# A change to a kernel

A Trainium2 kernel in raw Bass. Each change is traced through the code before it is run; then its result is given, and at the end why.

## The inputs

The reference program's inputs, by name, type and shape:

~~~text
x: float32 [6250, 256]
src: int32 [100000]
dst: int32 [100000]
edge_attr_64: float32 [100000, 64]
L0_gnn_Wq: float32 [256, 256]
L0_gnn_bq: float32 [256]
L0_gnn_Wk: float32 [256, 256]
L0_gnn_bk: float32 [256]
L0_gnn_Wv: float32 [256, 256]
L0_gnn_bv: float32 [256]
L0_gnn_We: float32 [256, 64]
L0_gnn_Wskip: float32 [256, 256]
L0_gnn_bskip: float32 [256]
L0_mix_Wq: float32 [256, 256]
L0_mix_bq: float32 [256]
L0_mix_Wk: float32 [256, 256]
L0_mix_bk: float32 [256]
L0_mix_Wv: float32 [256, 256]
L0_mix_bv: float32 [256]
L0_mix_Wo: float32 [256, 256]
L0_mix_bo: float32 [256]
L0_mix_W1: float32 [256, 1024]
L0_mix_b1: float32 [1024]
L0_mix_W2: float32 [1024, 256]
L0_mix_b2: float32 [256]
L0_mix_ln1_g: float32 [256]
L0_mix_ln1_b: float32 [256]
L0_mix_ln2_g: float32 [256]
L0_mix_ln2_b: float32 [256]
L0_ffn_Wr: float32 [256, 8]
L0_ffn_br: float32 [8]
L0_ffn_W1: float32 [8, 256, 256]
L0_ffn_b1: float32 [8, 256]
L0_ffn_g1: float32 [8, 256]
L0_ffn_be1: float32 [8, 256]
L0_ffn_m1: float32 [8, 256]
L0_ffn_v1: float32 [8, 256]
L0_ffn_W2: float32 [8, 256, 256]
L0_ffn_b2: float32 [8, 256]
L0_ffn_g2: float32 [8, 256]
L0_ffn_be2: float32 [8, 256]
L0_ffn_m2: float32 [8, 256]
L0_ffn_v2: float32 [8, 256]
L0_ffn_Wo: float32 [8, 256, 256]
L0_ffn_bo: float32 [8, 256]
~~~

## The kernel

This version passes the check below. Parts that the changes do not touch are left out, as marked.

~~~python
from contextlib import ExitStack
import numpy as np
import concourse.bass as bass
from concourse import mybir
F32 = mybir.dt.float32
I32 = mybir.dt.int32
F32R = mybir.dt.float32r
ALU = mybir.AluOpType
ACT = mybir.ActivationFunctionType
AX = mybir.AxisListType.X
N, E_, D, ED = 6250, 100000, 256, 64
H, C = 8, 32
T = 125
NT, ET = N // T, E_ // T
BN = 2 * T
NB = N // BN
FF = 1024
NX = 8
LN_EPS, BN_EPS, Z_EPS, S_EPS = 1e-5, 1e-3, 1e-6, 1e-16
EP, E2 = ET // 2, 2 * T
SB = 18
STEPS = NB * SB
SU = 6
SI = STEPS // SU
assert STEPS >= EP + NT - 1 and SB % SU == 0
RK, R, RA = 9, 6, 3
CH = 16
CE = E_ // CH
CT = ET // CH
RW = H + 2
PV = D + H
LAGD = 3
LAGQ = 4
LAGP = 2
LAG = 2
KV = 128 + H // 2
LAGS = 4
WALK = STEPS + LAGQ + SU
BIG = 1.0e30
SCALE = float(C) ** -0.5
R_GNN, R_MKV, R_BO, R_B2, R_G1, R_E1, R_G2, R_E2, R_BR = 0, 1024, 1536, 1792, 2048, 2304, 2560, 2816, 3072
ROWS = 3080
C_BQ, C_B1, C_G1, C_E1, C_FF = 0, 2, 10, 12, 14
COLS = C_FF + 10 * 16
def wait(eng, sem, value):
    if isinstance(value, int) and value <= 0:
        return
    eng.wait_ge(sem, value)
class Order:
    def __init__(self, eng, sem):
        self.eng, self.sem, self.n = eng, sem, 0
    def __call__(self, ins):
        self.n += 1
        ins.then_inc(self.sem, 1)
        self.eng.wait_ge(self.sem, self.n)
    def reset(self):
        self.eng.sem_clear(self.sem)
        self.n = 0
def build(nc, a, out):
    ctx = ExitStack()
    with ctx:
        def sb(name, shape, dt=F32):
            return ctx.enter_context(nc.sbuf_tensor(name, shape, dt))
        def sem(name):
            return ctx.enter_context(nc.semaphore(name))
        def dram(name, shape, dt=F32):
            return nc.dram_tensor(name, shape, dt).ap()
# ... lines 68 to 74 left out
        with early:
            weights = early.enter_context(nc.sbuf_tensor("weights", [128, 12288], F32))
            region_r = early.enter_context(nc.sbuf_tensor("region_r", [128, ET * (RW + 2) + ROWS], F32))
            region_s = early.enter_context(nc.sbuf_tensor("region_s", [128, 11400], F32))
# ... lines 79 to 107 left out
        ksum = sb("ksum", [128, 2])
# ... lines 109 to 193 left out
        fh = carve(None, 2, 2, BN)
        fh1h, fh1l, fh2h, fh2l = (parts_h[:, i] for i in range(4))
        fw = carve(None, 2, 2, NX, parts=T)
        fwt = carve(None, 2, BN, parts=NX)
        fyb = carve(None, 2, 2, D, parts=T)
        psum = ctx.enter_context(nc.psum_tensor("psum", [128, 8, 512], F32))
# ... lines 200 to 233 left out
        f_in = [sem(f"f_in{u}") for u in range(2)]
        f_xn, f_t, f_tc, f_lg, f_sm, f_ex, f_w = sem("f_xn"), sem("f_t"), sem("f_tc"), sem("f_lg"), sem("f_sm"), sem("f_ex"), sem("f_w")
        f_wt, f_wtc, f_h1, f_r1, f_h2, f_r2, f_y, f_ya = (
            sem("f_wt"), sem("f_wtc"), sem("f_h1"), sem("f_r1"), sem("f_h2"), sem("f_r2"), sem("f_y"), sem("f_ya"))
        f_bo, f_bo_done, f_outr = sem("f_bo"), sem("f_bo_done"), sem("f_outr")
        f_wh, f_wl, f_xh, f_r1h, f_r2h = sem("f_wh"), sem("f_wl"), sem("f_xh"), sem("f_r1h"), sem("f_r2h")
        f_stored = [sem(f"f_stored{u}") for u in range(2)]
        CONST_A, CONST_B = 16 * 6, 16 * 9
        block = ctx.enter_context(nc.Block())
        def node_rows(t_expr, k=1):
            return bass.ds(t_expr * T, k * T)
        def tile_pair(ref, place):
            return ref[:, bass.ds(place, 2, CH), :]
        def twice(eng, n, body, order=()):
            body(0, 0)
            body(1, 1)
            for o in order:
                o.reset()
            with eng.Fori(1, n // 2) as it:
                body(it * 2, 0)
                body(it * 2 + 1, 1)
                for o in order:
                    o.reset()
            if n % 2:
                body(n - 1, 0)
                for o in order:
                    o.reset()
        @block.sync
        def _(sp):
# ... lines 263 to 281 left out
            def store_a(t, u):
                sp.wait_ge(xnt_ready, t + 1)
                sp.wait_ge(xnb_ready, t + 1)
                sp.dma_start(xn_d[node_rows(t), :], xnb[:, u, :]).then_inc(a_stored[u], 16)
                sp.dma_start(xnt_d[:, :, node_rows(t)].rearrange("c p n -> p c n"), xnt[:, u]).then_inc(a_stored[u], 16)
                sp.wait_ge(gnn_out, t + 1)
                for i, tab in enumerate((k_tab, v_tab)):
                    sp.dma_start(tab[node_rows(t), :], kv[:, u, i * D:(i + 1) * D]).then_inc(a_stored[u], 16)
                sp.dma_start(skip_d[node_rows(t), :], skp[:, u, :]).then_inc(a_stored[u], 16)
# ... lines 291 to 304 left out
            def load_mix(b, u):
                wait(sp, m_x1, b - 1)
                sp.dma_start(mxt[:, u], xnt_d[:, :, bass.ds(b * BN, BN)].rearrange("c p n -> p c n")).then_inc(m_in[u], 16)
                sp.dma_start(mxn[:, u], xn_d[bass.ds(b * BN, BN), :].rearrange("(t p) d -> p t d", p=T)).then_inc(m_in[u], 16)
            def load_skip(b):
                wait(sp, m_outr, b)
                sp.dma_start(mres[:, :, :], skip_d[bass.ds(b * BN, BN), :].rearrange("(t p) d -> p t d", p=T)).then_inc(m_res_in, 16)
# ... lines 312 to 315 left out
            def load_dst(k, ra, reg):
                i = sp.snap(reg, min_val=0, max_val=EP - 1)
                wait(sp, hott_ready, k - RA + 1)
                sp.dma_start(dstb[:, ra, :], dst_all[bass.ds(i * E2, E2)].partition_broadcast(T)).then_inc(dstb_in[ra], 16)
            def b_body(b, u):
                load_mix(b, u)
                for s in range(SB):
# ... lines 323 to 328 left out
                    sp.dma_start(att_b[:, ra, :], a["attr_p"][:, bass.ds(i * T, T)]).then_inc(att_in[ra], 16)
                    if s >= LAGD or not (isinstance(b, int) and b == 0):
                        load_dst(k - LAGD, ra, late[s % SU])
                    if s == 0 and not (isinstance(b, int) and b < 2):
                        load_skip(b - 2)
                    if s == 11 and not (isinstance(b, int) and b < 2):
                        store_mix(b - 2)
            def store_mix(b):
                sp.wait_ge(m_outr, b + 1)
                sp.dma_start(res_d[bass.ds(b * BN, BN), :].rearrange("(t p) d -> p t d", p=T), mout[:, :, :]).then_inc(m_stored, 16)
            with nc.allow_non_contiguous_dma(reason="one row to every partition"):
                twice(sp, NB, b_body)
                sp.load(late, walk[0:1, 0, STEPS:STEPS + SU])
                for s in range(LAGD):
                    load_dst(STEPS - LAGD + s, s % RA, late[s])
            for b in (NB - 2, NB - 1):
                load_skip(b)
                store_mix(b)
            sp.wait_ge(score_done, STEPS)
            for i, name in enumerate(("w_x1", "w_x2", "w_xo")):
                sp.dma_start(wx[i].rearrange("p e c n -> p (e c) n"),
                             a[name].rearrange("(k p) n -> p k n", p=128)).then_inc(c_ff, 16)
            sp.wait_ge(m_stored, 16 * NB)
            dst_flat = a["dst"].rearrange("(c n) -> c n", c=CH)
            with nc.allow_non_contiguous_dma(reason="replicates dst over the heads"):
# ... lines 354 to 365 left out
            def d_body(it):
                sp.load(regs, walk[0:1, 0, bass.ds(it * SU + LAGD, SU)])
                for s in range(SU):
                    k, ra = it * SU + s, s % RA
                    i = sp.snap(regs[s], min_val=0, max_val=EP - 1)
                    wait(sp, ev_done, k - RA + 1)
                    sp.dma_start(att_d[:, ra, :], a["attr_p"][:, bass.ds(i * T, T)]).then_inc(attv_in[ra], 16)
# ... lines 373 to 375 left out
            sp.wait_ge(acc_done, STEPS)
            def load_res(b, u):
                if not (isinstance(b, int) and b < 2):
                    sp.wait_ge(f_xn, b - 1)
                sp.dma_start(fres[:, u], res_d[bass.ds(b * BN, BN), :].rearrange("(t p) d -> p t d", p=T)).then_inc(f_in[u], 16)
            def store_out(b, u):
                sp.wait_ge(f_outr, b + 1)
                sp.dma_start(out[bass.ds(b * BN, BN), :].rearrange("(t p) d -> p t d", p=T), fyb[:, u]).then_inc(f_stored[u], 16)
            load_res(0, 0)
            load_res(1, 1)
            def e_body(b, u):
                store_out(b, u)
                load_res(b + 2, u)
            e_body(0, 0)
            e_body(1, 1)
            with sp.Fori(1, (NB - 2) // 2) as it:
                e_body(it * 2, 0)
                e_body(it * 2 + 1, 1)
            e_body(NB - 3, 0)
            store_out(NB - 2, 1)
            store_out(NB - 1, 0)
            sp.wait_ge(f_stored[0], 16 * ((NB + 1) // 2))
            sp.wait_ge(f_stored[1], 16 * (NB // 2))
        @block.gpsimd
        def _(pool):
            pool.dma_start(wz[:, :], a["dst_last"].broadcast_to((SI, EP))).then_inc(last_in, 16)
            nc.gpsimd.iota(wi[:, :], [[T, EP]], base=0, channel_multiplier=0).then_inc(walk_steps, 1)
            nc.gpsimd.iota(walk_k[:, 0:SU], [[T, SU]], base=0, channel_multiplier=T * SU).then_inc(walk_steps, 1)
            nc.gpsimd.iota(walk_k[:, SU:2 * SU], [[1, SU]], base=0, channel_multiplier=SU).then_inc(walk_steps, 1)
            nc.gpsimd.iota(node_i[:, :], [[0, 1]], base=0, channel_multiplier=1).then_inc(walk_steps, 1)
            pool.dma_start(src_t[:, :], a["src_t"]).then_inc(c_walk, 16)
            pool.dma_start(dst_t[:, :], a["dst_t"]).then_inc(c_walk, 16)
            pool.wait_ge(skip_row_ready, 1)
            def a_body(t, u):
                pool.wait_ge(xn_ready, t + 1)
                if not (isinstance(t, int) and t < 2):
                    pool.wait_ge(a_stored[u], (t - u) * 40)
                nc.gpsimd.tensor_tensor(xnb[:, u, :], xn[:, u, :], rows[:, R_BO:R_BO + D], ALU.add)
                x_t = x_all[:, bass.ds(t, 1), :].rearrange("p o d -> p (o d)")
                nc.gpsimd.tensor_tensor(x_t, x_t, skip_row, ALU.add).then_inc(xnb_ready, 1)
            twice(pool, NT, a_body)
            for u in range(2):
                pool.wait_ge(a_stored[u], 16 * 5 * (NT // 2))
            def b_body(b):
                for s in range(SB):
                    k, r = b * SB + s, s % RK
                    pool.wait_ge(e_copied, k + 1)
                    pool.sem_inc(gather_go, 1)
                    for w in range(2):
                        nc.gpsimd.indirect_dma_start(
                            kg[r][:, w, :], None, k_tab, bass.IndirectOffsetOnAxis(idx[:, r, w:w + 1], 0), compute_op=ALU.add
                        ).then_inc(gathered[r], 16)
            b_body(0)
            with pool.Fori(1, NB) as b:
                b_body(b)
            def d_body(it):
                for s in range(SU):
                    pool.wait_ge(meta_ready, it * SU + s + 1)
                    pool.sem_inc(gather_go, 1)
                    for w in range(2):
                        nc.gpsimd.indirect_dma_start(
                            vg[:, s, w, :], None, v_tab,
                            bass.IndirectOffsetOnAxis(pv[:, s, w, D + H + 1:D + RW].bitcast(I32), 0), compute_op=ALU.add
                        ).then_inc(v_in[s], 16)
            d_body(0)
            with pool.Fori(1, SI) as it:
                d_body(it)
        @block.tensor
        def _(pe):
# ... lines 445 to 449 left out
            def turn(t, u):
                pe.wait_ge(xn_ready, t + 1)
                wait(pe, xnt_ready, t - 1)
                for c in range(2):
                    last = tr(psum[:, u, c * T:(c + 1) * T], xn[:, u, c * 128:(c + 1) * 128], ident[0:T, 0:T])
                last.then_inc(xn_turned, 1)
            def state(t, u):
                pe.wait_ge(kphi_ready, t + 1)
                for c in range(2):
                    last = mm(psum[:, 6 + c, 0:129], kphi[:, u, c * 128:(c + 1) * 128], vone[:, u, c, :],
                              start=False, stop=False)
                last.then_inc(state_done, 1)
            def a_body(t, u, first=False, last_tile=False):
                pe.wait_ge(xnt_ready, t + 1)
                for half, (read, done) in enumerate(((sq_read, sq_done), (gnn_out, kv_done))):
# ... lines 465 to 468 left out
                    last.then_inc(done, 1)
                if not last_tile:
                    turn(t + 1, 1 - u)
                wait(pe, kphi_ready, t - 1)
                for c in range(2):
                    last = mm(psum[0:T, 4 + u, :], xnt[:, u, c, :], wmkv[:, c, :], start=(c == 0), stop=(c == 1))
                last.then_inc(mkv_done, 1)
                if not first:
                    state(t - 1, 1 - u)
            turn(0, 0)
# ... lines 479 to 491 left out
            def eproj(k, s, turn_of, sets, att, there, done, copied):
                pe.wait_ge(there[s % RA], turn_of * 16)
                wait(pe, copied, k - sets + 1)
                for w in range(2):
                    last = mm(psum[0:T, s % sets * 2 + w, 0:D], att[:, s % RA, :],
                              we[:, w, :], start=True, stop=True)
                last.then_inc(done, 1)
            def qprod(k, s, reg):
                j = pe.snap(reg, min_val=0, max_val=NT - 1)
                pe.wait_ge(hott_ready, k + 1)
                wait(pe, mult_done, k - 1)
                for w in range(2):
                    last = mm(psum[0:T, 2 + s % 2, w * D:(w + 1) * D], hott[:, s % 2, w * T:(w + 1) * T],
                              q_all[:, bass.ds(j, 1), :].rearrange("p o d -> p (o d)"), start=True, stop=True)
                last.then_inc(q_done, 1)
            def mix(b, u, g):
                kind = g[0]
                if kind == "q":
                    o = g[1]
                    if o == 0:
                        pe.wait_ge(m_in[u], (b // 2 + 1) * 32 if isinstance(b, int) else (b - u) * 16 + 32)
                        wait(pe, m_x1, b)
                    for c in range(2):
# ... lines 515 to 544 left out
                elif kind == "up":
# ... lines 546 to 549 left out
                    if n == 2:
                        wait(pe, m_y_read, b)
                    if o == 0 and pair >= 2:
                        pe.wait_ge(m_hr, b * 4 + pair - 1)
                    for c in range(2):
                        last = mm(psum[:, 5 + pair % 2, o * BN:(o + 1) * BN], wm1[:, c, n * 128:(n + 1) * 128], mx1t[:, c, :],
                                  start=(c == 0), stop=(c == 1))
                    if o == 1:
                        last.then_inc(m_h, 1)
                elif kind == "down":
                    if g[1] == 0:
                        pe.wait_ge(m_hr, b * 4 + 4)
# ... lines 562 to 573 left out
            def b_body(b, u):
                for s in range(SB):
                    k = b * SB + s
                    if s % SU == 0:
                        pe.load(regs, walk[0:1, 1, bass.ds(k, SU)])
                    eproj(k, s, b * (SB // RA) + s // RA + 1, 1, att_b, att_in, e_done, e_copied)
                    if s >= LAGQ or not (isinstance(b, int) and b == 0):
                        qprod(k - LAGQ, s, regs[s % SU])
                    if s in late_at and not (isinstance(b, int) and b == 0):
                        mix(b - 1, 1 - u, late_at[s])
                    if s in mix_at:
                        mix(b, u, mix_at[s])
            twice(pe, NB, b_body)
            pe.load(regs, walk[0:1, 1, STEPS:STEPS + SU])
            for s in range(LAGQ):
                qprod(STEPS - LAGQ + s, s, regs[s])
            for g in late_at.values():
                mix(NB - 1, 0, g)
            pe.wait_ge(score_done, STEPS)
            for bt in range(CT):
# ... lines 594 to 602 left out
            def sums(k, s):
                pe.wait_ge(pv_ready, k + 1)
                bank = psum[0:T, 4 + s % 2, 0:PV]
                wait(pe, acc_done, k - 1)
                for w in range(2):
                    last = mm(bank, hot[:, s % RA, w, :], pv[:, s, w, 0:PV], start=(w == 0), stop=(w == 1))
                last.then_inc(sum_done, 1)
            def d_body(it):
                for s in range(SU):
                    k = it * SU + s
                    eproj(k, s, it * (SU // RA) + s // RA + 1, 2, att_d, attv_in, ev_done, meta_ready)
                    if s >= LAGS or not (isinstance(it, int) and it == 0):
                        sums(k - LAGS, (s - LAGS) % SU)
            d_body(0)
# ... lines 617 to 621 left out
            pe.wait_ge(acc_done, STEPS)
            def prelude(b, u):
                pe.wait_ge(f_xn, b + 1)
                wait(pe, f_tc, b)
                for t in range(2):
                    for c in range(2):
                        last = tr(psum[:, 6, c * BN + t * T:c * BN + (t + 1) * T], fxn[:, t, c * 128:(c + 1) * 128], ident[0:T, 0:T])
                last.then_inc(f_t, 1)
            def mm3(to, lhs, rhs, start, stop):
                mm(to, lhs[0], rhs[0], start=start, stop=False)
                mm(to, lhs[0], rhs[1], start=False, stop=False)
                return mm(to, lhs[1], rhs[0], start=False, stop=stop)
            def split_weights(b, e, i):
                if isinstance(b, int) and b == 0:
                    pe.wait_ge(f_wl, 1 + e * 3 + i + 1)
            def layer1(b, u, e):
                n = b * NX + e
                wait(pe, f_r1h, n - 1)
                split_weights(b, e, 0)
                for o in range(2):
                    for c in range(2):
                        last = mm3(psum[:, e % 2, o * BN:(o + 1) * BN], [w[0][:, e, c, o * 128:(o + 1) * 128] for w in (wxh, wxl)],
                                   [x[:, u, c, :] for x in (fxh, fxl)], c == 0, c == 1)
                last.then_inc(f_h1, 1)
            def layer2(b, u, e):
                n = b * NX + e
                pe.wait_ge(f_r1, n + 1)
                wait(pe, f_r2h, n - 1)
                split_weights(b, e, 1)
                for o in range(2):
                    for c in range(2):
                        last = mm3(psum[:, 2 + e % 2, o * BN:(o + 1) * BN], [w[1][:, e, c, o * 128:(o + 1) * 128] for w in (wxh, wxl)],
                                   [x[:, e % 2, c, :] for x in (fh1h, fh1l)], c == 0, c == 1)
                last.then_inc(f_h2, 1)
            def layer3(b, u, e):
                n = b * NX + e
                pe.wait_ge(f_r2, n + 1)
                wait(pe, f_ya, n - 1)
                split_weights(b, e, 2)
                for t in range(2):
                    for c in range(2):
                        last = mm3(psum[0:T, 4 + e % 2, t * D:(t + 1) * D], [x[:, e % 2, c, t * T:(t + 1) * T] for x in (fh2h, fh2l)],
                                   [w[2][:, e, c, :] for w in (wxh, wxl)], c == 0, c == 1)
                last.then_inc(f_y, 1)
            def router(b, u):
                pe.wait_ge(f_tc, b + 1)
                wait(pe, f_bo, b)
                if isinstance(b, int) and b == 0:
                    pe.wait_ge(f_wl, 1)
                for t in range(2):
                    for c in range(2):
                        last = mm3(psum[0:T, 7, t * NX:(t + 1) * NX], [x[:, u, c, t * T:(t + 1) * T] for x in (fxh, fxl)],
                                   [wr_h[:, c, :], wr_l[:, c, :]], c == 0, c == 1)
                last.then_inc(f_lg, 1)
            def weights_t(b, u):
                pe.wait_ge(f_w, b + 1)
                for t in range(2):
                    last = tr(psum[0:NX, 7, 256 + t * T:256 + (t + 1) * T], fw[:, u, t, :], ident[0:T, 0:T])
                last.then_inc(f_wt, 1)
            def bias_out(b, u):
                pe.wait_ge(f_wtc, b + 1)
                for t in range(2):
                    last = mm(psum[0:T, 7, t * D:(t + 1) * D], fwt[:, u, t * T:(t + 1) * T], bo_e[:, :], start=True, stop=True)
                last.then_inc(f_bo_done, 1)
            def e_body(b, u, last_block=False):
                router(b, u)
                for e in range(NX + 2):
                    if e < NX:
                        layer1(b, u, e)
                    if 1 <= e <= NX:
                        layer2(b, u, e - 1)
                    if e == 2:
                        bias_out(b, u)
                    if e >= 2:
                        layer3(b, u, e - 2)
                    if e == 1:
                        weights_t(b, u)
                    if e == 7 and not last_block:
                        prelude(b + 1, 1 - u)
            prelude(0, 0)
            e_body(0, 0)
            e_body(1, 1)
            with pe.Fori(1, NB // 2) as it:
                e_body(it * 2, 0)
                e_body(it * 2 + 1, 1)
            e_body(NB - 1, 0, last_block=True)
        @block.scalar
        def _(act):
            copy, fn = nc.scalar.copy, nc.scalar.activation
            order = Order(act, act_o)
            def a_body(t, u):
                act.wait_ge(xn_turned, t + 1)
                wait(act, mkv_done, t - 1)
                if not (isinstance(t, int) and t < 2):
                    act.wait_ge(a_stored[u], (t - u) * 40)
                copy(xnt[:, u].rearrange("p c n -> p (c n)"), psum[:, u, 0:2 * T]).then_inc(xnt_ready, 1)
                if not (isinstance(t, int) and t == 0):
                    phi_k(t - 1, 1 - u)
            def phi_k(t, u):
                act.wait_ge(kt_ready, t + 1)
                wait(act, kphi_ready, t - 1)
                fn(krelu[:, u, :], kt[:, u, :], ACT.Relu)
                fn(kexp[:, u, :], kt[:, u, :], ACT.Exp).then_inc(kexp_ready, 1)
# ... lines 725 to 732 left out
            def start_edges(k, s, reg):
                i = act.snap(reg, min_val=0, max_val=EP - 1)
                wait(act, red_done, k - RK + 1)
                copy(idx[:, s % RK, :], src_t[:, bass.ds(i * 2, 2)])
                act.wait_ge(e_done, k + 1)
                copy(kg[s % RK], psum[0:T, 0:2, 0:D]).then_inc(e_copied, 1)
            def one_hot(k, s, turn_of):
                act.wait_ge(dstb_in[s % RA], turn_of * 16)
                wait(act, q_done, k - 1)
                order(fn(hott[:, s % 2, :], dstb[:, s % RA, :], ACT.Abs, bias=jneg[:, bass.ds(k, 1)]))
                fn(hott[:, s % 2, :], hott[:, s % 2, :], ACT.Relu, bias=1.0, scale=-1.0).then_inc(hott_ready, 1)
            def mix(b, g):
                if g == "phi":
# ... lines 746 to 749 left out
                    last.then_inc(m_exp, 1)
                elif g == "turn":
                    act.wait_ge(m_att, b + 1)
                    copy(mat[:, :, :].rearrange("p c n -> p (c n)"), psum[:, 4, 0:2 * BN]).then_inc(m_at, 1)
                elif g == "turn1":
                    act.wait_ge(m_t, b + 1)
                    for c in range(2):
                        last = fn(mx1t[:, c, :], psum[:, 4, c * BN:(c + 1) * BN], ACT.Identity,
                                  scale=cols[:, C_G1 + c:C_G1 + c + 1], bias=cols[:, C_E1 + c:C_E1 + c + 1])
                    last.then_inc(m_tc, 1)
                else:
                    pair = g
                    act.wait_ge(m_h, b * 4 + pair + 1)
# ... lines 763 to 768 left out
            def b_body(b, u):
                for s in range(SB):
                    k = b * SB + s
                    if s % SU == 0:
                        act.load(regs, walk[0:1, 0, bass.ds(k + LAGD, SU)])
                    start_edges(k, s, regs[s % SU])
                    if s >= LAGD or not (isinstance(b, int) and b == 0):
                        one_hot(k - LAGD, (s - LAGD) % SB, b * (SB // RA) + s // RA)
                    if s in mix_at:
                        mix(b, mix_at[s])
                    if s in late_at and not (isinstance(b, int) and b == 0):
                        mix(b - 1, late_at[s])
            twice(act, NB, b_body, (order,))
            for s in range(LAGD):
                one_hot(STEPS - LAGD + s, SB - LAGD + s, STEPS // RA)
            for g in late_at.values():
                mix(NB - 1, g)
            order.reset()
            act.wait_ge(score_done, STEPS)
# ... lines 788 to 798 left out
            def d_body(it):
                act.load(regs, walk[0:1, 2, bass.ds(it * SU + LAGP, SU)])
                for s in range(SU):
                    k = it * SU + s
                    place = act.snap(regs[s], min_val=0, max_val=ET - CH - 1)
                    wait(act, sum_done, k - R + 1)
                    copy(pv[:, s, :, D:D + RW], tile_pair(rec, place))
                    act.wait_ge(ev_done, k + 1)
                    copy(vg[:, s, :, :], psum[0:T, s % 2 * 2:s % 2 * 2 + 2, 0:D]).then_inc(meta_ready, 1)
            d_body(0)
            with act.Fori(1, SI) as it:
                d_body(it)
            act.wait_ge(acc_done, STEPS)
            def turned_x(b, u):
                act.wait_ge(f_t, b + 1)
                if not (isinstance(b, int) and b < 2):
                    act.wait_ge(f_h1, (b - 1) * NX)
                copy(fxh[:, u].rearrange("p c n -> p (c n)"), psum[:, 6, 0:2 * BN]).then_inc(f_xh, 1)
            def upper_weights(e):
                for i in range(3):
                    copy(wxh[i][:, e].rearrange("p c n -> p (c n)"), wx[i][:, e].rearrange("p c n -> p (c n)")).then_inc(f_wh, 1)
            def relu(done, used, low, ready, bk, to, layer, b, e):
                n = b * NX + e
                act.wait_ge(done, n + 1)
                wait(act, low, n)
                for o in range(2):
                    col = e * 2 + o
                    last = fn(fh[:, layer, o, :], psum[:, bk + e % 2, o * BN:(o + 1) * BN], ACT.Relu,
                              bias=bns[:, layer, 1, col:col + 1], scale=bns[:, layer, 0, col:col + 1])
                order(last)
                wait(act, used, n - 1)
                copy(to[:, e % 2].rearrange("p c n -> p (c n)"), fh[:, layer].rearrange("p c n -> p (c n)")).then_inc(ready, 1)
            def e_body(b, u, last_block=False):
                for e in range(NX + 1):
                    if isinstance(b, int) and b == 0 and e < NX - 2:
                        upper_weights(e + 2)
                    if e < NX:
                        relu(f_h1, f_h2, f_r1, f_r1h, 0, fh1h, 0, b, e)
                    if e == 0:
                        act.wait_ge(f_sm, b + 1)
                        fn(fsm[:, u, 0:16], fsm[:, u, 0:16], ACT.Exp).then_inc(f_ex, 1)
                    if e >= 1:
                        relu(f_h2, f_y, f_r2, f_r2h, 2, fh2h, 1, b, e - 1)
                    if e == 1:
                        act.wait_ge(f_wt, b + 1)
                        copy(fwt[:, u, :], psum[0:NX, 7, 256:256 + BN]).then_inc(f_wtc, 1)
                    if e == 7 and not last_block:
                        turned_x(b + 1, 1 - u)
            act.wait_ge(c_ff, 48)
            copy(wr_h[:, :, :], wr[:, :, :]).then_inc(f_wh, 1)
            upper_weights(0)
            upper_weights(1)
            act.wait_ge(bn_ready, 2)
            turned_x(0, 0)
            e_body(0, 0)
            e_body(1, 1)
            order.reset()
            with act.Fori(1, NB // 2) as it:
                e_body(it * 2, 0)
                e_body(it * 2 + 1, 1)
                order.reset()
            e_body(NB - 1, 0, last_block=True)
        @block.vector
        def _(dve):
            tt, ts, stt = nc.vector.tensor_tensor, nc.vector.tensor_scalar, nc.vector.scalar_tensor_tensor
            order = Order(dve, dve_o)
            def signal(ins, sem, value):
                ins.then_inc(sem, 1)
                dve.wait_ge(sem, value)
            def root_start(x, eps, y):
                order(ts(x, x, eps, None, ALU.add))
                order(ts(y.bitcast(I32), x.bitcast(I32), 1, None, ALU.logical_shift_right))
                order(ts(y.bitcast(I32), y.bitcast(I32), -1.0, float(0x5F3759DF), ALU.mult, ALU.add))
            def root_step(x, y, t):
                order(stt(t, y, 0.5, y, ALU.mult, ALU.mult))
                order(tt(t, t, x, ALU.mult))
                order(stt(y, t, 1.5, y, ALU.subtract, ALU.mult, reverse0=True))
            def rsqrt(x, eps, y, t):
                root_start(x, eps, y)
                for _ in range(3):
                    root_step(x, y, t)
            var, root, scratch = stats[:, :, 7:8], stats[:, :, 8:9], stats[:, :, 9:10]
            def norm_stats(x):
                for t in range(2):
                    i = nc.vector.bn_stats(stats[:, t, 0:6], x[:, t, :])
                order(i)
                for t in range(2):
                    i = nc.vector.bn_aggr(stats[:, t, 6:8], stats[:, t, 0:6])
                order(i)
            def norm_apply(x, to):
                for t in range(2):
                    i = ts(to[:, t, :], x[:, t, :], stats[:, t, 6:7], stats[:, t, 8:9], ALU.subtract, ALU.mult)
                return i
            def norm2(x, to):
                norm_stats(x)
                rsqrt(var, LN_EPS, root, scratch)
                return norm_apply(x, to)
            def row2(at):
                return rows[:, at:at + D].unsqueeze(1).broadcast_to((T, 2, D))
            nc.vector.memset(we[:, :, :].rearrange("p w d -> p (w d)"), 0.0).then_inc(we_zero, 1)
            nc.vector.memset(zero, 0.0)
# ... lines 900 to 922 left out
            def ln(t, u):
                wait(dve, xn_turned, t - 1)
                wait(dve, xnb_ready, t - 1)
                one, st = bass.ds(t, 1), xstat[:, bass.ds(t, 1), :].rearrange("p o k -> p (o k)")
                ts(xn[:, u, :], x_all[:, one, :].rearrange("p o d -> p (o d)"), st[:, 0:1], st[:, 2:3],
                   ALU.subtract, ALU.mult).then_inc(xn_ready, 1)
            def phi_k(t, u):
                dve.wait_ge(kexp_ready, t + 1)
                wait(dve, state_done, t - 1)
                stt(kphi[:, u, :], kexp[:, u, :], 1.0, krelu[:, u, :], ALU.min, ALU.add).then_inc(kphi_ready, 1)
            def tables(t, u):
                dve.wait_ge(sq_done, t + 1)
                dve.wait_ge(xnb_ready, t + 1)
                if not (isinstance(t, int) and t < 2):
                    dve.wait_ge(a_stored[u], (t - u) * 40)
                x_t = x_all[:, bass.ds(t, 1), :].rearrange("p o d -> p (o d)")
# ... lines 939 to 947 left out
            def a_body(t, u, last_tile=False):
                if not last_tile:
                    ln(t + 1, 1 - u)
                if not (isinstance(t, int) and t == 0):
                    phi_k(t - 1, 1 - u)
                tables(t, u)
# ... lines 954 to 989 left out
            def multiply(k, s, turn_of):
                dve.wait_ge(gathered[s % RK], turn_of * 32)
                dve.wait_ge(q_done, k + 1)
                flat = kg[s % RK].rearrange("p w d -> p (w d)")
                tt(flat, flat, psum[0:T, 2 + s % 2, :], ALU.mult).then_inc(mult_done, 1)
            def total(k, s):
                dve.wait_ge(mult_done, k + 1)
                wait(dve, score_done, k - 2)
                nc.vector.tensor_reduce(part[:, s % 3, :], kg[s % RK].rearrange("p w (h c) -> p (w h) c", c=C),
                                        AX, ALU.add).then_inc(red_done, 1)
            def keep(k, s, reg):
                to = tile_pair(score_rows, dve.snap(reg, min_val=0, max_val=ET - CH - 1))
                dve.wait_ge(red_done, k + 1)
                wait(dve, score_done, k)
                tt(to, to, part[:, s % 3, :].rearrange("p (w h) -> p w h", w=2), ALU.add).then_inc(score_done, 1)
            def mix(b, u, g):
# ... lines 1006 to 1021 left out
                elif g == "sum1":
                    dve.wait_ge(m_o, b + 1)
                    dve.wait_ge(m_in[u], (b // 2 + 1) * 32 if isinstance(b, int) else (b - u) * 16 + 32)
                    order(tt(my[:, u], psum[0:T, 7, :].rearrange("p (t d) -> p t d", t=2), mxn[:, u], ALU.add))
                    norm_stats(my[:, u])
# ... lines 1027 to 1120 left out
            def add(k, s, reg):
                j = dve.snap(reg, min_val=0, max_val=NT - 1)
                dve.wait_ge(sum_done, k + 1)
                wait(dve, acc_done, k)
                to = acc[:, bass.ds(j, 1), :].rearrange("p o f -> p (o f)")
                tt(to, to, psum[0:T, 4 + s % 2, 0:PV], ALU.add).then_inc(acc_done, 1)
            def d_body(it):
                dve.load(regs, walk[0:1, 1, bass.ds(it * SU + LAGQ - LAG, SU)])
                for s in range(SU):
# ... lines 1130 to 1135 left out
                    tt(pv[:, s, :, 0:D].rearrange("p w (h c) -> p w h c", h=H), vg[:, s].rearrange("p w (h c) -> p w h c", h=H),
                       pv[:, s, :, D:PV].unsqueeze(3).broadcast_to((T, 2, H, C)), ALU.mult).then_inc(pv_ready, 1)
                    if s >= LAG or not (isinstance(it, int) and it == 0):
                        add(k - LAG, s, regs[s])
            d_body(0)
# ... lines 1141 to 1146 left out
            def residual(b, u):
                dve.wait_ge(f_in[u], (b // 2 + 1) * 16 if isinstance(b, int) else (b - u) * 8 + 16)
                wait(dve, f_t, b)
                both = acc[:, bass.ds(b * 2, 2), :]
                rs = fsm[:, u, 16:32].rearrange("p (t h) -> p t h", t=2)
                order(ts(rs, both[:, :, D:PV], S_EPS, None, ALU.add))
                order(nc.vector.reciprocal(rs, rs))
                for t in range(2):
                    one = acc[:, bass.ds(b * 2 + t, 1), :].rearrange("p o f -> p (o f)")
                    i = tt(fgn[:, t, :].rearrange("p (h c) -> p h c", h=H), one[:, 0:D].rearrange("p (h c) -> p h c", h=H),
                           rs[:, t, :].unsqueeze(2).broadcast_to((T, H, C)), ALU.mult)
                order(i)
                order(tt(fx2[:, u], fgn, fres[:, u], ALU.add))
                norm_stats(fx2[:, u])
            def residual_norm(b, u):
                norm_apply(fx2[:, u], fxn).then_inc(f_xn, 1)
            def lower_x(b, u):
                dve.wait_ge(f_xh, b + 1)
                tt(fxl[:, u].rearrange("p c n -> p (c n)"), psum[:, 6, 0:2 * BN],
                   fxh[:, u].rearrange("p c n -> p (c n)").bitcast(F32), ALU.subtract).then_inc(f_tc, 1)
            def lower_weights(e):
                for i in range(3):
                    dve.wait_ge(f_wh, 1 + e * 3 + i + 1)
                    tt(wxl[i][:, e].rearrange("p c n -> p (c n)"), wx[i][:, e].rearrange("p c n -> p (c n)"),
                       wxh[i][:, e].rearrange("p c n -> p (c n)").bitcast(F32), ALU.subtract).then_inc(f_wl, 1)
            def lower(upper_ready, ready, used, up, low, layer, b, e):
                n = b * NX + e
                dve.wait_ge(upper_ready, n + 1)
                wait(dve, used, n - 1)
                tt(low[:, e % 2].rearrange("p c n -> p (c n)"), fh[:, layer].rearrange("p c n -> p (c n)"),
                   up[:, e % 2].rearrange("p c n -> p (c n)").bitcast(F32), ALU.subtract).then_inc(ready, 1)
            logits = [fsm[:, u, 0:16].rearrange("p (t e) -> p t e", t=2) for u in range(2)]
            mx = stats[:, :, 12:13]
            def router(b, u):
                dve.wait_ge(f_lg, b + 1)
                lg = logits[u]
                order(tt(lg, psum[0:T, 7, 0:16].rearrange("p (t e) -> p t e", t=2),
                         rows[:, R_BR:R_BR + NX].unsqueeze(1).broadcast_to((T, 2, NX)), ALU.add))
                order(nc.vector.tensor_reduce(mx, lg, AX, ALU.max))
                tt(lg, lg, mx.broadcast_to((T, 2, NX)), ALU.subtract).then_inc(f_sm, 1)
            def gates(b, u):
                dve.wait_ge(f_ex, b + 1)
                order(nc.vector.tensor_reduce(mx, logits[u], AX, ALU.add))
                order(nc.vector.reciprocal(mx, mx))
                signal(tt(fw[:, u], logits[u], mx.broadcast_to((T, 2, NX)), ALU.mult), f_w, b + 1)
            def bias_out(b, u):
                dve.wait_ge(f_bo_done, b + 1)
                if not (isinstance(b, int) and b < 2):
                    dve.wait_ge(f_stored[u], (b - u) * 8)
                signal(tt(fyb[:, u], psum[0:T, 7, :].rearrange("p (t d) -> p t d", t=2), fx2[:, u], ALU.add), f_bo, b + 1)
            def gate(b, u, e):
                n = b * NX + e
                dve.wait_ge(f_y, n + 1)
                for t in range(2):
                    i = stt(fyb[:, u, t, :], psum[0:T, 4 + e % 2, t * D:(t + 1) * D], fw[:, u, t, e:e + 1], fyb[:, u, t, :],
                            ALU.mult, ALU.add)
                signal(i, f_ya, n + 1)
            def e_body(b, u, last_block=False):
                router(b, u)
                for e in range(NX + 2):
                    if isinstance(b, int) and b == 0 and 1 <= e < NX:
                        lower_weights(e)
                    if e < NX:
                        lower(f_r1h, f_r1, f_h2, fh1h, fh1l, 0, b, e)
                    if e == 0:
                        gates(b, u)
                    if 1 <= e <= NX:
                        lower(f_r2h, f_r2, f_y, fh2h, fh2l, 1, b, e - 1)
                    if e == 2:
                        bias_out(b, u)
                    if e >= 2:
                        gate(b, u, e - 2)
                    if not last_block:
                        if e == 2:
                            residual(b + 1, 1 - u)
                        elif e == 3:
                            root_start(var, LN_EPS, root)
                            root_step(var, root, scratch)
                        elif e == 4:
                            root_step(var, root, scratch)
                            root_step(var, root, scratch)
                        elif e == 5:
                            residual_norm(b + 1, 1 - u)
                        elif e == 8:
                            lower_x(b + 1, 1 - u)
                order(nc.vector.memset(ksum[:, 0:1], 0.0))
                dve.sem_inc(f_outr, 1)
            residual(0, 0)
            rsqrt(var, LN_EPS, root, scratch)
            residual_norm(0, 0)
            dve.wait_ge(f_wh, 1)
            tt(wr_l[:, :, :], wr[:, :, :], wr_h[:, :, :].bitcast(F32), ALU.subtract).then_inc(f_wl, 1)
            lower_weights(0)
            lower_x(0, 0)
            e_body(0, 0)
            e_body(1, 1)
            order.reset()
            with dve.Fori(1, NB // 2) as it:
                e_body(it * 2, 0)
                e_body(it * 2 + 1, 1)
                order.reset()
            e_body(NB - 1, 0, last_block=True)
_OUT = (N, D)
def kernel(**inputs):
    import concourse.bacc as bacc
    from concourse.bass_utils import run_bass_kernel_spmd
    g = {k: np.asarray(v) for k, v in inputs.items()}
    def gnn(n):
        return g["L0_gnn_" + n]
    def mix(n):
        return g["L0_mix_" + n]
    def ffn(n):
        return g["L0_ffn_" + n]
    def columns(v):
        return np.ascontiguousarray(v.reshape(-1, 128).T)
    row = np.concatenate([gnn("bskip"), gnn("bq"), gnn("bk"), gnn("bv"), mix("bk"), mix("bv"), mix("bo"), mix("b2"),
                          mix("ln1_g"), mix("ln1_b"), mix("ln2_g"), mix("ln2_b"), ffn("br")])
    dst = g["dst"].astype(np.int32, copy=False)
    src = g["src"].astype(np.int32, copy=False)
    def by_tile(v):
        return v.reshape(ET, T).T
    arrays = {
        "x": g["x"],
        "dst": dst,
        "src_t": by_tile(src),
        "dst_t": by_tile(dst),
        "dst_last": dst.reshape(EP, E2)[:, E2 - 1].reshape(1, EP),
        "attr_p": g["edge_attr_64"].reshape(EP, 2, T, ED).transpose(1, 3, 0, 2).reshape(2 * ED, EP * T),
        "w_gnn": np.concatenate([gnn("Wskip").T, gnn("Wq").T, gnn("Wk").T, gnn("Wv").T], 1),
        "w_e": np.ascontiguousarray(gnn("We").T),
        "w_mkv": np.concatenate([mix("Wk"), mix("Wv")], 1),
        "w_mq": mix("Wq"), "w_mo": mix("Wo"), "w_m1": mix("W1"), "w_m2": mix("W2"),
        "w_x1": ffn("W1").reshape(NX * D, D), "w_x2": ffn("W2").reshape(NX * D, D), "w_xo": ffn("Wo").reshape(NX * D, D),
        "w_r": ffn("Wr"), "bo_e": ffn("bo"),
        "rows": np.ascontiguousarray(np.broadcast_to(row, (T, ROWS))),
        "cols": np.concatenate([columns(mix("bq")), columns(mix("b1")), columns(mix("ln1_g")), columns(mix("ln1_b"))]
                               + [columns(ffn(n + i)) for i in "12" for n in ("b", "g", "be", "m", "v")], 1),
        "ident": np.eye(128, dtype=np.float32),
        "blockm": np.kron(np.eye(128 // C, dtype=np.float32), np.ones((C, C), np.float32)),
        "iota": np.ascontiguousarray(np.broadcast_to(np.arange(T, dtype=np.float32), (T, T))),
    }
    arrays = {k: np.ascontiguousarray(v) for k, v in arrays.items()}
    from concourse import mybir as _mybir
    nc = bacc.Bacc("TRN2", target_bir_lowering=False, num_devices=1)
    aps = {n: nc.dram_tensor("in_" + n, v.shape, _mybir.dt.from_np(v.dtype), kind="ExternalInput").ap()
           for n, v in arrays.items()}
    out = nc.dram_tensor("out_0", _OUT, F32, kind="ExternalOutput").ap()
    build(nc, aps, out)
    r = run_bass_kernel_spmd(nc, [{"in_" + n: v for n, v in arrays.items()}], core_ids=[0])
    return r.results[0]["out_0"]
~~~

## The check

Each version is built for the chip and then run in the instruction-level simulator with its race detector on. The run must end, and the outputs must be finite and agree with the reference within bounds. A version can fail by a data race, a semaphore race, a deadlock, NaN or inf, wrong values, a read of memory that it has not written, or a refusal by the build. The simulator fills memory that was never written with NaN and refuses most reads of bytes that still belong to an earlier tile. The race detector takes semaphore waits and drains, with what follows from them, as order. Queue order serves between TensorE's matmuls and transposes, except in the row-tile case below; on another engine it does not order a compute instruction's write after an earlier compute instruction's read, whatever the distance. It also counts as data races, when nothing orders them, two engines on one PSUM bank and 32-partition quadrant, reads included; two matmuls from different row tiles of one tiling mode into one bank and quadrant; and two Pool instructions in which different Q7 cores both read or both write the same 16 partitions, the cores being counted from each operand's start partition. A wait on an engine's compute instruction covers its earlier compute instructions. Most reads of SBUF or PSUM bytes last written under another tensor's name are refused, padding included.

## Change 1, to the kernel above

~~~diff
--- before.py
+++ after.py
@@ -244,6 +244,10 @@
             return bass.ds(t_expr * T, k * T)
         def tile_pair(ref, place):
             return ref[:, bass.ds(place, 2, CH), :]
+        def before(b, e, d):
+            if e >= d:
+                return b, e - d
+            return None if isinstance(b, int) and b == 0 else (b - 1, e - d + NX)
         def twice(eng, n, body, order=()):
             body(0, 0)
             body(1, 1)
@@ -384,8 +388,8 @@
             load_res(0, 0)
             load_res(1, 1)
             def e_body(b, u):
+                load_res(b + 2, u)
                 store_out(b, u)
-                load_res(b + 2, u)
             e_body(0, 0)
             e_body(1, 1)
             with sp.Fori(1, (NB - 2) // 2) as it:
@@ -643,7 +647,7 @@
                         last = mm3(psum[:, e % 2, o * BN:(o + 1) * BN], [w[0][:, e, c, o * 128:(o + 1) * 128] for w in (wxh, wxl)],
                                    [x[:, u, c, :] for x in (fxh, fxl)], c == 0, c == 1)
                 last.then_inc(f_h1, 1)
-            def layer2(b, u, e):
+            def layer2(b, e):
                 n = b * NX + e
                 pe.wait_ge(f_r1, n + 1)
                 wait(pe, f_r2h, n - 1)
@@ -653,7 +657,7 @@
                         last = mm3(psum[:, 2 + e % 2, o * BN:(o + 1) * BN], [w[1][:, e, c, o * 128:(o + 1) * 128] for w in (wxh, wxl)],
                                    [x[:, e % 2, c, :] for x in (fh1h, fh1l)], c == 0, c == 1)
                 last.then_inc(f_h2, 1)
-            def layer3(b, u, e):
+            def layer3(b, e):
                 n = b * NX + e
                 pe.wait_ge(f_r2, n + 1)
                 wait(pe, f_ya, n - 1)
@@ -684,27 +688,31 @@
                     last = mm(psum[0:T, 7, t * D:(t + 1) * D], fwt[:, u, t * T:(t + 1) * T], bo_e[:, :], start=True, stop=True)
                 last.then_inc(f_bo_done, 1)
             def e_body(b, u, last_block=False):
-                router(b, u)
-                for e in range(NX + 2):
-                    if e < NX:
-                        layer1(b, u, e)
-                    if 1 <= e <= NX:
-                        layer2(b, u, e - 1)
+                for e in range(NX):
+                    layer1(b, u, e)
+                    if before(b, e, 1):
+                        layer2(*before(b, e, 1))
+                    if e == 1:
+                        weights_t(b, u)
+                    if before(b, e, 2):
+                        layer3(*before(b, e, 2))
                     if e == 2:
                         bias_out(b, u)
-                    if e >= 2:
-                        layer3(b, u, e - 2)
-                    if e == 1:
-                        weights_t(b, u)
+                    if e == 6 and not last_block:
+                        prelude(b + 1, 1 - u)
                     if e == 7 and not last_block:
-                        prelude(b + 1, 1 - u)
+                        router(b + 1, 1 - u)
             prelude(0, 0)
+            router(0, 0)
             e_body(0, 0)
             e_body(1, 1)
             with pe.Fori(1, NB // 2) as it:
                 e_body(it * 2, 0)
                 e_body(it * 2 + 1, 1)
             e_body(NB - 1, 0, last_block=True)
+            layer2(NB - 1, NX - 1)
+            layer3(NB - 1, NX - 2)
+            layer3(NB - 1, NX - 1)
         @block.scalar
         def _(act):
             copy, fn = nc.scalar.copy, nc.scalar.activation
@@ -812,6 +820,7 @@
             def turned_x(b, u):
                 act.wait_ge(f_t, b + 1)
                 if not (isinstance(b, int) and b < 2):
+                    act.wait_ge(f_lg, b)
                     act.wait_ge(f_h1, (b - 1) * NX)
                 copy(fxh[:, u].rearrange("p c n -> p (c n)"), psum[:, 6, 0:2 * BN]).then_inc(f_xh, 1)
             def upper_weights(e):
@@ -829,20 +838,19 @@
                 wait(act, used, n - 1)
                 copy(to[:, e % 2].rearrange("p c n -> p (c n)"), fh[:, layer].rearrange("p c n -> p (c n)")).then_inc(ready, 1)
             def e_body(b, u, last_block=False):
-                for e in range(NX + 1):
+                for e in range(NX):
                     if isinstance(b, int) and b == 0 and e < NX - 2:
                         upper_weights(e + 2)
-                    if e < NX:
-                        relu(f_h1, f_h2, f_r1, f_r1h, 0, fh1h, 0, b, e)
+                    relu(f_h1, f_h2, f_r1, f_r1h, 0, fh1h, 0, b, e)
                     if e == 0:
                         act.wait_ge(f_sm, b + 1)
                         fn(fsm[:, u, 0:16], fsm[:, u, 0:16], ACT.Exp).then_inc(f_ex, 1)
-                    if e >= 1:
-                        relu(f_h2, f_y, f_r2, f_r2h, 2, fh2h, 1, b, e - 1)
+                    if before(b, e, 1):
+                        relu(f_h2, f_y, f_r2, f_r2h, 2, fh2h, 1, *before(b, e, 1))
                     if e == 1:
                         act.wait_ge(f_wt, b + 1)
                         copy(fwt[:, u, :], psum[0:NX, 7, 256:256 + BN]).then_inc(f_wtc, 1)
-                    if e == 7 and not last_block:
+                    if e == 6 and not last_block:
                         turned_x(b + 1, 1 - u)
             act.wait_ge(c_ff, 48)
             copy(wr_h[:, :, :], wr[:, :, :]).then_inc(f_wh, 1)
@@ -858,6 +866,7 @@
                 e_body(it * 2 + 1, 1)
                 order.reset()
             e_body(NB - 1, 0, last_block=True)
+            relu(f_h2, f_y, f_r2, f_r2h, 2, fh2h, 1, NB - 1, NX - 1)
         @block.vector
         def _(dve):
             tt, ts, stt = nc.vector.tensor_tensor, nc.vector.tensor_scalar, nc.vector.scalar_tensor_tensor
@@ -1194,7 +1203,7 @@
                 if not (isinstance(b, int) and b < 2):
                     dve.wait_ge(f_stored[u], (b - u) * 8)
                 signal(tt(fyb[:, u], psum[0:T, 7, :].rearrange("p (t d) -> p t d", t=2), fx2[:, u], ALU.add), f_bo, b + 1)
-            def gate(b, u, e):
+            def gate(b, e, u):
                 n = b * NX + e
                 dve.wait_ge(f_y, n + 1)
                 for t in range(2):
@@ -1202,22 +1211,24 @@
                             ALU.mult, ALU.add)
                 signal(i, f_ya, n + 1)
             def e_body(b, u, last_block=False):
-                router(b, u)
-                for e in range(NX + 2):
-                    if isinstance(b, int) and b == 0 and 1 <= e < NX:
+                for e in range(NX):
+                    if before(b, e, 3):
+                        gate(*before(b, e, 3), u if e >= 3 else 1 - u)
+                    if e == 2 and before(b, e, 3):
+                        stored(b - 1)
+                    if e == 0:
+                        router(b, u)
+                    if isinstance(b, int) and b == 0 and e >= 1:
                         lower_weights(e)
-                    if e < NX:
-                        lower(f_r1h, f_r1, f_h2, fh1h, fh1l, 0, b, e)
+                    lower(f_r1h, f_r1, f_h2, fh1h, fh1l, 0, b, e)
                     if e == 0:
                         gates(b, u)
-                    if 1 <= e <= NX:
-                        lower(f_r2h, f_r2, f_y, fh2h, fh2l, 1, b, e - 1)
+                    if before(b, e, 1):
+                        lower(f_r2h, f_r2, f_y, fh2h, fh2l, 1, *before(b, e, 1))
                     if e == 2:
                         bias_out(b, u)
-                    if e >= 2:
-                        gate(b, u, e - 2)
                     if not last_block:
-                        if e == 2:
+                        if e == 1:
                             residual(b + 1, 1 - u)
                         elif e == 3:
                             root_start(var, LN_EPS, root)
@@ -1227,9 +1238,10 @@
                             root_step(var, root, scratch)
                         elif e == 5:
                             residual_norm(b + 1, 1 - u)
-                        elif e == 8:
+                        elif e == 6:
                             lower_x(b + 1, 1 - u)
-                order(nc.vector.memset(ksum[:, 0:1], 0.0))
+            def stored(b):
+                dve.wait_ge(f_ya, b * NX + NX)
                 dve.sem_inc(f_outr, 1)
             residual(0, 0)
             rsqrt(var, LN_EPS, root, scratch)
@@ -1246,6 +1258,10 @@
                 e_body(it * 2 + 1, 1)
                 order.reset()
             e_body(NB - 1, 0, last_block=True)
+            lower(f_r2h, f_r2, f_y, fh2h, fh2l, 1, NB - 1, NX - 1)
+            for e in range(NX - 3, NX):
+                gate(NB - 1, e, 0)
+            stored(NB - 1)
 _OUT = (N, D)
 def kernel(**inputs):
     import concourse.bacc as bacc
~~~

### Trace

**Step 1, the hunks in order.**
- `before(b, e, d)`: new helper giving the expert `d` places back, crossing into block `b - 1`, or None in block 0.
- SP `e_body`: `load_res(b + 2, u)` now precedes `store_out(b, u)`; touches `fres`, `f_in`, `f_xn`, `f_outr`, `f_stored`.
- PE `layer2`, `layer3`: parameter `u` dropped.
- PE `e_body`: 8 trips instead of 10, layers 2 and 3 run into the next block, `prelude` at e=6, `router(b+1)` at e=7; `router(0, 0)` at the start and a tail of three layers. Banks 0 to 7.
- ACT `turned_x`: added wait on `f_lg`.
- ACT `e_body`: 8 trips, second relu across blocks, `turned_x` at e=6, tail relu.
- DVE `gate`: arguments reordered.
- DVE `e_body`: gate lag 3, `residual` at e=1, `lower_x` at e=6, the ordered `ksum` memset gone, `stored` added, tail added.

**Step 2, helper and indices.** For b=0, e=0, d=1 the result is None. For b=1, e=0, d=1 it is (0, 7). For b=`it*2`, e=2, d=3 it is (`it*2-1`, 7). Every returned tuple is truthy, even one starting with 0. With n = b*8+e, the global expert numbers stay consecutive, and 8 is even, so `e % 2` slots alternate across the border. `gate(*before(b, e, 3), u if e >= 3 else 1 - u)` gives e=0..2 the previous block's `fyb` and `fw` half. Slots are consistent.

**Step 3, SP order.** Could the loads starve `residual`? DVE block b at e=1 runs `residual(b+1)` and needs `load_res(b+1)`. SP issues that in iteration b-1, after `store_out(b-2)`, which waits `f_outr >= b-1`; `stored(b-2)` ran in block b-1 at e=2. For b=2: load 3 follows store 0, signalled in block 1. Its own wait is `f_xn >= 2`, met in block 0 at e=5. Overwriting `fres[:, u]` with b+2 waits `f_xn >= b+1`, after the ordered add that read it. Last trips: 22 loads 24, then stores 22, 23, 24. No starvation, and one load per `f_in[u]` is in flight: its predecessor was waited on by `residual`.

**Step 4, PE against ACT and DVE, middle trip n.** PE runs layer1(n), layer2(n-1), layer3(n-2).
- layer1(n) waits `f_r1h >= n-1`: relu of n-2, an earlier ACT trip.
- layer2(n-1) waits `f_r1 >= n`: `lower(n-1)` at DVE trip n-1; `f_r2h >= n-2` is older.
- layer3(n-2) waits `f_r2 >= n-1`: lower2(n-2) at DVE trip n-1, and `f_ya >= n-3`: gate(n-4), also DVE trip n-1.
- ACT relu1(n) waits `f_r1 >= n` and `f_h2 >= n-1`, both from trip n-1. relu2(n-1) waits `f_r2 >= n-1` and `f_y >= n-2`: layer3(n-3) at PE trip n-1.
- DVE gate(n-3) waits `f_y >= n-2`, from PE trip n-1; lower2(n-1) waits `f_r2h >= n`, ACT trip n.
No dependency points to a later trip. These same waits protect PSUM banks 0 to 5 and the `fh1*`, `fh2*`, `fh` slots.

**Step 5, side jobs within trips.** At e=0 DVE router needs `f_lg >= b+1`, produced in PE block b-1 at e=7 (or before block 0). ACT Exp waits `f_sm`; DVE gates waits `f_ex` after lower1(b,0), whose `f_r1h` ACT gave before Exp. PE `weights_t` at e=1 waits `f_w`. PE `bias_out` at e=2 waits ACT's e=1 copy; DVE `bias_out` at e=2 follows. At e=5 `residual_norm(b+1)` gives `f_xn = b+2`; PE prelude e=6, ACT `turned_x` e=6, DVE `lower_x` e=6, PE router e=7 with `f_tc >= b+2`. In block 0 `lower_weights(6)` precedes `lower_x`, so layer1(0,6) is not held by it. The chain is acyclic.

**Step 6, bank 7.** Does the early router land on live data? Router(b+1) writes columns 0:16 after `wait(pe, f_bo, b)` with its own b = b+1: DVE has finished reading bank 7 for block b. `weights_t(b+1)` waits `f_w >= b+2`, after DVE read the logits. `bias_out` waits `f_wtc`, after ACT read columns 256 on. Two engines never hold the bank together. Each router accumulation group ends before the next one starts, so clearing bits, which the Trainium skill's PSUM page says a first matmul does bank-wide, loses nothing.

**Step 7, bank 6 and the split x.** `prelude(b+1)` waits `f_tc >= b+1`, after both readers of block b. ACT copy, then DVE via `f_xh`. `fxh[:, 1-u]` was last read by layer1(b-1,7): `turned_x(b+1)` waits `f_h1 >= b*8`, exactly that count. Its `f_lg >= b+1` is router(b), from block b-1. `lower_x` overwrites `fxl` behind `f_xh`, inheriting that order.

**Step 8, the removed memset.** `order(nc.vector.memset(ksum[:, 0:1], 0.0))` carried a full DVE wait before `f_outr`. What replaces it? gate(b-1,7) ends in `signal(i, f_ya, n + 1)`, waited on, then `stored(b-1)` waits `f_ya >= b*8` before `dve.sem_inc(f_outr, 1)`. At b=1 that is 8 gates and f_outr=1. A wait on the last covers both t halves. `order.reset()` remains safe, since each ordered increment is waited for at once, and the static count restarts per loop trip.

**Step 9, DVE buffers with moved `residual`.** It writes `stats` 0:8 at e=1; `norm_apply(b)` read them in block b-1 e=5, and later gate signals there wait past it. `fx2[:, 1-u]` was read by bias_out(b-1), waited through `f_bo`. `fxn` is overwritten at e=5; `residual` already waited `f_t >= b+1`, the read by prelude(b). `mx` sits in column 12, apart; gates rewrites it only after `f_ex`, which follows `f_sm`. `fw[:, u]` is rewritten at block b e=0; gate(b-2,7) finished in block b-1 e=2. `fyb[:, u]` waits `f_stored[u] >= (b-u)*8`: b=2 wants 16, store 0, released by block 1. All reuse is separated by waits.

**Step 10, weights in block 0 and tail.** layer2(0,7) and layer3(0,6), (0,7) run in block 1 with int 0, so `split_weights` still waits `f_wl`. Tail: PE layer2(199) needs `f_r1 >= 200`, from DVE e=7; relu2(199) needs `f_y >= 198`, from PE trip 199. DVE lower2(199), then gates 197, 198, 199. layer3(199) waits `f_ya >= 198`, which gate 197 gives ahead of any need for 199. `stored(24)` waits 200; SP stores block 24. Counts end exactly.

**Step 11, weighing.** `stored` is defined after `e_body` but before its calls. Left-out lines around `carve` decide overlays that the diff does not alter. No fault was found. The riskiest new access is the early router write into bank 7 beside `bias_out`'s reader; `wait(pe, f_bo, b)` closes it. The forecast is a clean run, with small doubt left for the builder's handling of extra register expressions.

Verdict before the run: it passes the check (chance of passing: 90 in 100).

### Result

The version passed the check.

## Why change 1 passed

A near version deadlocked:

~~~text
DeadlockException: Deadlock detected!
simulate(): machine quiescent with 7 timeline(s) still parked — deadlock:
  Core 0: DVE waits for SP, SP waits for DVE.
  The program has branches, so an instruction said to be still to come may never run.
  Core 0: DVE is stuck at I-13462 (EventSemaphore, just before kernel.py:1161): f_in0 (Sem210) is 16 and must be >= 32. SP I-2001 (DMACopy, kernel.py:384) would add 16, but comes 1 instruction after I-1999, where SP is stuck; 2 more instructions would add to it.
[cut]
~~~

From that version to this one:

~~~diff
--- before.py
+++ after.py
@@ -389,6 +389,6 @@
             load_res(1, 1)
             def e_body(b, u):
+                load_res(b + 2, u)
                 store_out(b, u)
-                load_res(b + 2, u)
             e_body(0, 0)
             e_body(1, 1)
~~~

The place most easily broken is the loop between SP and DVE. In block b+1, DVE runs `residual(b + 1, 1 - u)`, that is residual(b+2), at e=1. Only at e=2 does it reach `stored(b - 1)`, which raises `f_outr` to b+1. So residual(b+2) must find its input loaded before block b is released for storing.

SP's `e_body` now issues `load_res(b + 2, u)` first. Its only wait, `f_xn >= b + 1`, was met earlier by DVE. `store_out(b, u)` with `f_outr >= b + 1` comes after. For residual(2) in block 1, load 2 needs `f_xn >= 1`, given by `residual_norm(0, 0)` before block 0.

The near version stored first. SP waited in store_out(0) for `f_outr >= 1` (likely the place of I-1999), due at e=2 of block 1. DVE stood at e=1 of that block on `f_in0`, 16 where 32 was needed, which is `(2 // 2 + 1) * 16`. The message names SP's DMACopy I-2001, likely load_res(2), as the missing 16.

Rule, from the code and the message: a queue blocked on a wait cannot issue the transfer behind it. In the old kernel store-first was safe, because block b raised `f_outr` at its own end, before block b+1 asked for load b+2.

On a chip. No chip run of this version is shown, and a pass in the simulator leaves that open.

The trace in hindsight. Step 3 decided it. It follows load 3 behind store 0, whose signal comes in block 1, while residual(3) is wanted in block 2. Its counts recompute: `f_xn >= 2` for load 3, and 22 loading 24 before stores 22, 23 and 24. It does not remark that the old order would hang, and step 11 names the bank 7 write as the riskiest access instead. The pass settles, for the simulator, the doubt about register expressions and the bank 7 reuse. Step 11 leaves the overlays around `carve` to left-out lines; the verdict does not rest on them.

To carry over. When a software pipeline moves a consumer's input wait earlier and its completion signal later, recheck every queue that issues the next load behind a store waiting for that signal, using the first trip's real semaphore values.
